# A change to a kernel

A Trainium2 kernel in raw Bass. Each change is traced through the code before it is run; then its result is given, and at the end why.

## The inputs

The reference program's inputs, by name, type and shape:

~~~text
x: float32 [625, 512]
src: int32 [20625]
dst: int32 [20625]
edge_type_4: int32 [20625]
edge_weight: float32 [20625]
L0_gnn_W_self: float32 [512, 512]
L0_gnn_b_self: float32 [512]
L0_gnn_W_rel: float32 [4, 512, 512]
L0_gnn_b_rel: float32 [4, 512]
L0_gnn_ln1_g: float32 [512]
L0_gnn_ln1_b: float32 [512]
L0_gnn_ln2_g: float32 [512]
L0_gnn_ln2_b: float32 [512]
L0_gnn_W_ffn1: float32 [512, 1024]
L0_gnn_b_ffn1: float32 [1024]
L0_gnn_W_ffn2: float32 [1024, 512]
L0_gnn_b_ffn2: float32 [512]
~~~

## The kernel

This version passes the check below. Parts that the changes do not touch are left out, as marked.

~~~python
from contextlib import ExitStack
import concourse.bass as bass
from concourse import mybir
F32 = mybir.dt.float32
F32R = mybir.dt.float32r
F16 = mybir.dt.float16
I32 = mybir.dt.int32
ALU = mybir.AluOpType
ACT = mybir.ActivationFunctionType
AX = mybir.AxisListType
P = 128
LO_SCALE = 4096.0
EPS = 1e-5
def gnn_layer(nc, x, src, dst, etype, ew, W_self, b_self, W_rel, b_rel, ln1_g, ln1_b, ln2_g, ln2_b,
              W1, b1, W2, b2, out):
    N, D = x.shape
    E = src.shape[0]
    R = W_rel.shape[0]
    F = W1.shape[1]
    KD = D // P
    KF = F // P
    NT = -(-N // P)
    NP = NT * P
    ROWS = [min(P, N - c * P) for c in range(NT)]
    SPREAD = 16
    SPANS = [[(0, m)] if m % SPREAD == 0 else [(0, m - m % SPREAD), (m - m % SPREAD, m)] for m in ROWS]
    LOADED = [16 * len(spans) for spans in SPANS]
    EK = N // 5
    ET = E // EK
    EG = 3
    EP = ET // EG
    BW = 16
    BC = BW * R
    NB = NP // BW
    HB = 4
    HC = HB * BC
    HD = HB * BW
    NQ = NB // HB
    SL = 6
    RATE = round(EK * N / E)
    LAG, LEAD = 7, 6
    WINDOW = [(max(0, RATE * j - LAG), min(BW, RATE * j + LEAD)) for j in range(SL)]
    WD = max(hi - lo for lo, hi in WINDOW)
    W0 = [min(lo, BW - WD) for lo, _ in WINDOW]
    WK = WD * R
    RING = 2 * SL
    LATE = 2 * HB
    assert EK * ET == E and EG * EP == ET and R * EK <= 512
    UC = 1024
    EARLY = 3
    FG = [(0, 3 * P), (3 * P, NP - 3 * P)]
    base = nc.sbuf_base + (-nc.sbuf_base) % 64
    def sb(name, shape, dt, kb):
        return nc.alloc_sbuf_tensor_at(name, shape, dt, offset=base + int(kb * 1024))
    wrel_hi = sb("wrel_hi", [P, R, KD, D], F32R, 0)
    wrel_lo = sb("wrel_lo", [P, R, KD, D], F32R, 32)
    wself_hi = sb("wself_hi", [P, KD, D], F32R, 64)
    wself_lo = sb("wself_lo", [P, KD, D], F32R, 72)
    x1T_hi = sb("x1T_hi", [P, KD, NP], F32R, 64)
    x1T_lo = sb("x1T_lo", [P, KD, NP], F32R, 74)
    onehot = sb("onehot", [P, RING, NP], F16, 84)
    wkey = sb("wkey", [P, RING, 2 * WK], F16, 99)
# ... lines 63 to 65 left out
    AT_hi = sb("AT_hi", [P, 2, NT, HC], F32R, 102)
    AT_lo = sb("AT_lo", [P, 2, NT, HC], F32R, 112)
# ... lines 68 to 80 left out
    wkey_3 = sb("wkey_3", [P, SL, 2 * WK], F16, 186.5)
    fields = sb("fields", [P, 4, ET + SL], F32, 191)
    iota_src = sb("iota_src", [P, NP], F16, 193.75)
    zeros = sb("zeros", [P, 64], F16, 195.125)
    ident = sb("ident", [P, P], F32, 195.25)
    ones_r = sb("ones_r", [P, P], F32R, 195.75)
    ones = ones_r[:, :].bitcast(F32)
    key_off = sb("key_off", [P, NB, 4], F32, 196.25)
    SB = 3
    slot = sb("slot", [P, SB, 4, SL], F32, 196.875)
    A_diag = sb("A_diag", [P, HD, R], F32, 197.25)
    brel_sb = sb("brel_sb", [R, D], F32, 198.25)
    tbuf = sb("tbuf", [P, D], F32, 200.25)
    D4 = sb("D4", [R, P], F32, 204.25)
    small = sb("small", [P, 160], F32, 204.75)
    away = sb("away", [P, NP], F16, 205.5)
    f_i32 = sb("f_i32", [P, NB + 8], I32, 206.75)
    raw = sb("raw", [EP, 4, EG * EK], I32, 102)
    TF = sb("TF", [EP, 4, EG * EK], F32, 108)
    w16 = sb("w16", [EP, EG * EK], F16, 114)
    iota_blk = sb("iota_blk", [P, NB], F32, 115)
    ind = sb("ind", [EP, EG, NB], F32, 115.25)
    ov = sb("ov", [EP, EG, NB], F32, 116)
# ... lines 104 to 142 left out
    gslot = small[:, 124:128]
    psA = nc.alloc_psum_tensor("psA", [P, NT, 512], F32)
    psG = nc.alloc_psum_tensor("psG", [P, 2, 512], F32)
    psX = nc.alloc_psum_tensor("psX", [P, 512], F32)
    ctx = ExitStack()
    with ctx:
        def sem(name):
            return ctx.enter_context(nc.semaphore(name))
# ... lines 151 to 153 left out
        consts_in = sem("consts_in")
# ... lines 155 to 183 left out
        hT_a = sem("hT_a")
        hT_b = sem("hT_b")
        self_ps = sem("self_ps")
        turned = sem("turned")
        xpad = sem("xpad")
        self_ev = sem("self_ev")
        gath = sem("gath")
        oh_act = sem("oh_act")
        away_in = sem("away_in")
        keq_in = sem("keq_in")
        blk_in = sem("blk_in")
        blk_used = sem("blk_used")
        gen_in = sem("gen_in")
        gen_m = sem("gen_m")
        gen_used = sem("gen_used")
        A_ps = sem("A_ps")
        A_lo_ev = sem("A_lo_ev")
        A_ev = sem("A_ev")
        AT_a = sem("AT_a")
        AT_b = sem("AT_b")
        D_m = sem("D_m")
        G_ps = sem("G_ps")
        G_a = sem("G_a")
        G_b = sem("G_b")
        D_ps = sem("D_ps")
        D_ev = sem("D_ev")
        deg_ps = sem("deg_ps")
        deg_m = sem("deg_m")
        deg_ev = sem("deg_ev")
        W_ps = sem("W_ps")
        t_out = sem("t_out")
        ln1_s = sem("ln1_s")
        ln1_v = sem("ln1_v")
        ln1_r = sem("ln1_r")
        ln1_n = sem("ln1_n")
# ... lines 219 to 222 left out
        xT_b = sem("xT_b")
# ... lines 224 to 242 left out
        U_SELF, U_REL = 2, 2 + 2 * R
# ... lines 244 to 249 left out
        NU = len(units)
        def stage_view(u):
            v = stage[:, u % 3, :]
            return v if U_REL <= u < U_W1 else v.rearrange("p (k n) -> p k n", k=2)
        def ring(b):
            i = b % 2 if b < LATE else (b - LATE) % 3
            if i == 2:
                return onehot_3[:, :, :], wkey_3[:, :, :]
            return onehot[:, i * SL:(i + 1) * SL, :], wkey[:, i * SL:(i + 1) * SL, :]
        def ring_free(eng, b):
            if b >= LATE + 3:
                eng.wait_ge(blk_used, b - 2)
            elif b == LATE + 2:
                eng.wait_ge(*split(U_REL - 1))
                eng.wait_ge(*split(U_REL - 2))
                eng.wait_ge(*split(1))
            elif b >= 2:
                eng.wait_ge(blk_used, b - 1)
        LAST_3 = max(b for b in range(LATE, NB) if (b - LATE) % 3 == 2)
        DVE_UNITS = [1] + list(range(U_REL, U_W1))
        POOL_UNITS = [u for u in range(NU) if u not in DVE_UNITS]
        def split(u):
            if u in DVE_UNITS:
                return w_lo_dve, DVE_UNITS.index(u) + 1
            return w_lo, POOL_UNITS.index(u) + 1
        def f32(ap):
            return ap.bitcast(F32)
        def G_banks(q):
            return (psG if q < NQ - 1 else psA[:, 0:2, :])[:, :, :].rearrange("p b (k n) -> p (b k) n", k=2)
        def U_bank(i):
            return psA[:, (i + 2) % NT, :]
        def self_bank(c):
            return [psX[:, :], psG[:, 1, :]][c % 2]
        def ybank(c):
            return [psG[:, 0, :], psG[:, 1, :], psX[:, :]][c % 3]
        def low_part(eng, u):
            eng.wait_ge(w_hi, u + 1)
            done = split(u)[0]
            eng.tensor_tensor(units[u][2], stage_view(u), f32(units[u][1]), ALU.subtract).then_inc(done, 1)
        def ln1_pool(c):
            g, pool, m = nc.gpsimd, nc.gpsimd, ROWS[c]
            pool.wait_ge(ln1_v, c + 1)
            g.tensor_scalar(ve1[0:m], mv1[0:m, 1:2], EPS, None, ALU.add).then_inc(ln1_s, 1)
            pool.wait_ge(ln1_s, 2 * c + 1)
            g.tensor_tensor(rs1[0:m], ve1[0:m], mhalf[0:m, 0:1], ALU.pow).then_inc(ln1_r, 1)
            pool.wait_ge(xhat_in, c + 1)
            g.tensor_tensor(tbuf[0:m, :], tbuf[0:m, :], g1_bc[0:m, :], ALU.mult).then_inc(ln1_s, 1)
            pool.wait_ge(ln1_s, 2 * c + 2)
            g.tensor_tensor(x1[0:m, c, :], tbuf[0:m, :], b1_bc[0:m, :], ALU.add).then_inc(x1_in, 1)
        def ln1_act(c):
            a, m = nc.scalar, ROWS[c]
            a.wait_ge(ln1_n, c + 1)
            a.activation(tbuf[0:m, :], tbuf[0:m, :], ACT.Identity, scale=rs1[0:m], bias=nm1[0:m]).then_inc(xhat_in, 1)
        def turn_act(c):
            a, m = nc.scalar, ROWS[c]
            a.wait_ge(xT_ps, c + 1)
            a.copy(x1T_hi[:, :, c * P:c * P + m],
                   psX[:, :].rearrange("p (k m) -> p k m", k=KD)[:, :, 0:m]).then_inc(xT_a, 1)
        @block.sync
        def _(sp):
            sp.dma_start(raw[:, 1, :], dst.rearrange("(p e) -> p e", p=EP)).then_inc(dst_in, 16)
            sp.dma_start(raw[:, 2, :], etype.rearrange("(p e) -> p e", p=EP)).then_inc(edges_in, 16)
            for c in range(NT):
                for p0, p1 in SPANS[c]:
                    sp.dma_start(h32[p0:p1, c, :], x[c * P + p0:c * P + p1, :]).then_inc(x_in[c], 16)
            for u in range(NU):
                if u == 3:
                    for buf, vec in ((bself_bc, b_self), (g1_bc, ln1_g), (b1_bc, ln1_b)):
                        row = vec.rearrange("(a d) -> a d", a=1)
                        sp.dma_start(buf[:, :], row.broadcast_to([P, D])).then_inc(consts_in, 16)
                    sp.dma_start(brel_sb[:, :], b_rel).then_inc(consts_in, 16)
                    with nc.allow_non_contiguous_dma("bias by partition"):
                        sp.dma_start(bf1, b1.rearrange("(f p) -> p f", p=P)).then_inc(consts_in, 16)
                if u >= 3:
                    sp.wait_ge(*split(u - 3))
                if u == U_REL:
                    sp.wait_ge(blk_used, LAST_3 + 1)
                sp.dma_start(stage_view(u), units[u][0]).then_inc(stage_in[u % 3], 16)
            sp.wait_ge(W_ps, NT)
            for c in range(NT):
                for p0, p1 in SPANS[c]:
                    sp.dma_start(x_again[p0:p1, c, :], x[c * P + p0:c * P + p1, :]).then_inc(late_in, 16)
            for buf, v in ((g2_bc, ln2_g), (b2_bc, ln2_b), (bf2_bc, b2)):
                sp.dma_start(buf[:, :], v.rearrange("(a d) -> a d", a=1).broadcast_to([P, D])).then_inc(late_in, 16)
            for c in range(NT):
                sp.wait_ge(y_out, c + 1)
                for p0, p1 in SPANS[c]:
                    sp.dma_start(out[c * P + p0:c * P + p1, :], ybuf[p0:p1, c % 2, :]).then_inc(out_done[c % 2], 16)
            for i in range(2):
                sp.wait_ge(out_done[i], sum(LOADED[c] for c in range(i, NT, 2)))
        @block.gpsimd
        def _(pool):
            chain = [0]
            def link(ins):
                chain[0] += 1
                ins.then_inc(pchain, 1)
                pool.wait_ge(pchain, chain[0])
            g = nc.gpsimd
            g.iota(iota_blk[:, :], [[BW, NB]], base=0, channel_multiplier=0, allow_small_or_imprecise_dtypes=True)
            g.iota(negt, [[-1, EG]], base=0, channel_multiplier=-EG, allow_small_or_imprecise_dtypes=True)
            g.memset(mhalf, -0.5)
            g.memset(ones[:, :], 1.0).then_inc(blk_iotas, 1)
            g.iota(iota_src[:, :], [[1, NP]], base=0, channel_multiplier=0, allow_small_or_imprecise_dtypes=True)
            for j in range(SL):
                g.iota(iota_win[:, j, :], [[1, WK]], base=W0[j] * R, channel_multiplier=0,
                       allow_small_or_imprecise_dtypes=True)
            link(g.memset(key_off[:, :, :], 0.0))
            g.iota(key_off[:, :, 1], [[BC, NB]], base=0, channel_multiplier=0, allow_small_or_imprecise_dtypes=True)
            link(g.memset(ident[:, :], 0.0))
            g.affine_select(out=ident[:, :], in_=ident[:, :], compare_op=ALU.not_equal, fill=1.0, base=0,
                            pattern=[[-1, P]], channel_multiplier=1)
            g.memset(zeros[:, :], 0.0).then_inc(iotas, 1)
            pool.wait_ge(xstat, 1)
            link(g.tensor_scalar(var_e, mv[:, :, 1], EPS, None, ALU.add))
            g.tensor_tensor(rstd, var_e, mhalf, ALU.pow).then_inc(xrstd, 1)
            pool.wait_ge(xnmr, 1)
            low_part(pool, 0)
            pool.wait_ge(consts_in, 16 * 5)
            for c in range(NT):
                m = ROWS[c]
                pool.wait_ge(h_act, c + 1)
                g.tensor_tensor(x1[0:m, c, :], h32[0:m, c, :], bself_bc[0:m, :], ALU.add).then_inc(h_bs, 1)
            for c in range(NT):
                m = ROWS[c]
                pool.wait_ge(h_his, c + 1)
                g.tensor_tensor(h_lo[0:m, c, :], h32[0:m, c, :], f32(h_hi[0:m, c, :]), ALU.subtract).then_inc(h_los, 1)
            for u in range(U_SELF, U_REL):
                if u == U_REL - 2:
                    pool.wait_ge(self_ps, NT)
                low_part(pool, u)
            for c in range(NT):
                ln1_pool(c)
            pool.wait_ge(W_ps, NT)
            for u in range(U_W1, NU):
                low_part(pool, u)
            pool.wait_ge(late_in, sum(LOADED) + 16 * 3)
            for c in range(NT):
                m = ROWS[c]
                pool.wait_ge(xT_ps, c + 1)
                g.tensor_tensor(x_again[0:m, c, :], x_again[0:m, c, :], b2_bc[0:m, :], ALU.add)
                g.tensor_tensor(x1[0:m, c, :], x1[0:m, c, :], bf2_bc[0:m, :], ALU.add).then_inc(x1b, 1)
            for c in range(NT):
                m, b = ROWS[c], c % 2
                pool.wait_ge(ln2_v, c + 1)
                link(g.tensor_scalar(ve2[0:m, b:b + 1], mv2[0:m, b, 1:2], EPS, None, ALU.add))
                g.tensor_tensor(rs2[0:m, b:b + 1], ve2[0:m, b:b + 1], mhalf[0:m, 0:1], ALU.pow).then_inc(ln2_r, 1)
        @block.scalar
        def _(act):
            a = nc.scalar
            act.dma_start(raw[:, 3, :], ew.bitcast(I32).rearrange("(p e) -> p e", p=EP)).then_inc(edges_in, 16)
            act.dma_start(raw[:, 0, :], src.rearrange("(p e) -> p e", p=EP)).then_inc(edges_in, 16)
            def high_part(u):
                act.wait_ge(stage_in[u % 3], 16 * (u // 3 + 1))
                if u == U_REL:
                    act.wait_ge(blk_used, NB)
                if u == U_W1:
                    act.wait_ge(G_ps, 2 * NQ)
                a.copy(units[u][1], stage_view(u)).then_inc(w_hi, 1)
            act.wait_ge(blk_iotas, 1)
            a.activation(nm1, ones[:, 0:1], ACT.Relu).then_inc(table_in, 1)
            act.wait_ge(edges_in, 16 * 3)
            a.copy(w16[:, :], raw[:, 3, :].bitcast(F32)).then_inc(w_high_in, 1)
            act.wait_ge(w_high_in, 1)
            a.copy(TF[:, 2, :], w16[:, :]).then_inc(w_high_in, 1)
            a.copy(TF[:, 0, :], raw[:, 0, :]).then_inc(srcs, 1)
            high_part(0)
            high_part(1)
            act.wait_ge(xnmr, 1)
            def h_of(c):
                m = ROWS[c]
                a.activation(h32[0:m, c, :], h32[0:m, c, :], ACT.Relu, scale=rstd[0:m, c:c + 1],
                             bias=nmr[0:m, c:c + 1]).then_inc(h_act, 1)
            def h_high(c):
                a.copy(h_hi[0:ROWS[c], c, :], h32[0:ROWS[c], c, :]).then_inc(h_his, 1)
            def hT_high(c):
                m = ROWS[c]
                act.wait_ge(hT_ps, c + 1)
                if c >= 2:
                    act.wait_ge(self_ps, c - 1)
                a.copy(hT[c % 2][:, 0, :, 0:m],
                       psG[:, 0, :].rearrange("p (k m) -> p k m", k=KD)[:, :, 0:m]).then_inc(hT_a, 1)
            def onehot_last(b):
                act.wait_ge(gath, b + 1)
                if b == 0:
                    act.wait_ge(iotas, 1)
                ring_free(act, b)
                if b >= 1:
                    act.wait_ge(oh_act, b)
                a.activation(away[0:EK, :], iota_src[0:EK, :], ACT.Abs, scale=-1.0,
                             bias=slot[0:EK, b % SB, 0, SL - 1:SL]).then_inc(away_in, 1)
                act.wait_ge(away_in, b + 1)
                a.activation(ring(b)[0][0:EK, SL - 1, :], away[0:EK, :], ACT.Relu, scale=-1.0,
                             bias=ones[0:EK, 0:1]).then_inc(oh_act, 1)
            h_of(0)
            h_of(1)
            hT_high(0)
            for c in range(2, NT):
                h_of(c)
            hT_high(1)
            onehot_last(0)
            onehot_last(1)
            high_part(U_SELF)
            act.wait_ge(h_act, NT)
            for c in range(NT):
                h_high(c)
# ... lines 455 to 459 left out
            def A_low_weights(q):
                act.wait_ge(A_ps, q + 1)
                if q >= 1:
                    act.wait_ge(AT_b, q)
                a.mul(A32[:, :, :], psA[:, :, HC:2 * HC], 1.0 / LO_SCALE).then_inc(A_lo_ev, 1)
            def A_high(q):
                act.wait_ge(A_ev, q + 1)
                if q >= 2:
                    act.wait_ge(G_ps, 2 * (q - 1))
                a.copy(AT_hi[:, q % 2, :, :], A32[:, :, :]).then_inc(AT_a, 1)
            def G_high(q, banks):
                act.wait_ge(G_ps, 2 * q + banks[-1] + 1)
                if q == 0:
                    act.wait_ge(h_bs, NT)
                    act.wait_ge(h_los, NT)
                    act.wait_ge(self_ps, NT)
                if q % 2 == 0 and q >= 2:
                    act.wait_ge(W_ps, q // 2)
                h, k0, k1 = q % 2, 2 * banks[0], 2 * banks[-1] + 2
                a.copy(G_hi[:, k0:k1, :, h * HD:(h + 1) * HD],
                       G_banks(q)[:, k0:k1, :].rearrange("p k (d r) -> p k r d", r=R)).then_inc(G_a, len(banks))
# ... lines 481 to 523 left out
            for g0, n in FG:
                for f in range(KF):
                    if i == NT:
                        turn_act(NT - 1)
                    act.wait_ge(U_ps, i + 1)
                    if i >= 2:
                        act.wait_ge(U_b, i - 1)
                    a.activation(u32[:, i % 2, 0:n], U_bank(i)[:, 0:n], ACT.Gelu,
                                 bias=bf1[:, f:f + 1]).then_inc(U_g, 1)
# ... lines 533 to 536 left out
        def _(dve):
            v = nc.vector
            chain = [0]
            def link(ins):
                chain[0] += 1
                ins.then_inc(dchain, 1)
                dve.wait_ge(dchain, chain[0])
            def firsts(q):
                return [dve.value_load(f_i32[0:1, HB * q + i:HB * q + i + 1], min_val=0, max_val=ET)
                        for i in range(HB)]
# ... lines 547 to 554 left out
            dve.wait_ge(fcnt, 1)
            v.tensor_copy(f_i32[:, 0:NB], psX[:, 0:NB]).then_inc(first_in, 1)
            v.tensor_copy(fcol[:, :], psX[:, 0:NB]).then_inc(first_in, 1)
            v.memset(fields[:, :, ET:ET + SL], -1.0)
            def row_stats(c):
                dve.wait_ge(x_in[c], LOADED[c])
                return v.bn_stats(stats[0:ROWS[c], c, :], h32[0:ROWS[c], c, :])
# ... lines 562 to 566 left out
            link(v.tensor_tensor(TF[:, 3, :], raw[:, 3, :].bitcast(F32), TF[:, 2, :], ALU.subtract))
            v.tensor_scalar(TF[:, 3, :], TF[:, 3, :], LO_SCALE, None, ALU.mult).then_inc(efields, 1)
            for c in range(1, NT):
                i = row_stats(c)
# ... lines 571 to 584 left out
            v.scalar_tensor_tensor(out=nmr, in0=mv[:, :, 0], scalar=-1.0, in1=rstd, op0=ALU.mult,
                                   op1=ALU.mult).then_inc(xnmr, 1)
            def pick(b, first):
                if b >= SB:
                    dve.wait_ge(oh_act, b - SB + 1)
                off = key_off[0:EK, b, :].unsqueeze(2).broadcast_to([EK, 4, SL])
                v.tensor_tensor(slot[0:EK, b % SB, :, :], fields[0:EK, :, bass.ds(first, SL)], off,
                                ALU.subtract).then_inc(gath, 1)
            def build(b):
                dve.wait_ge(gath, b + 1)
                f = slot[0:EK, b % SB, :, :]
                v.tensor_tensor(keq[0:EK, b % 2, :, :], iota_win[0:EK, :, :],
                                f[:, 1, :].unsqueeze(2).broadcast_to([EK, SL, WK]), ALU.is_equal).then_inc(keq_in, 1)
                ring_free(dve, b)
                if (b + 1) % HB:
                    pick(b + 1, r[(b + 1) % HB])
                oh, wk = ring(b)
                for j in range(SL - 1):
                    v.tensor_scalar(oh[0:EK, j, :], iota_src[0:EK, :], f[:, 0, j:j + 1], None, ALU.is_equal)
                dve.wait_ge(keq_in, b + 1)
                v.tensor_tensor(wk[0:EK, :, :].rearrange("e s (h n) -> e s h n", h=2),
                                keq[0:EK, b % 2, :, :].unsqueeze(2).broadcast_to([EK, SL, 2, WK]),
                                f[:, 2:4, :].rearrange("e h s -> e s h").unsqueeze(3).broadcast_to([EK, SL, 2, WK]),
                                ALU.mult).then_inc(blk_in, 1)
            def low_A(q):
                dve.wait_ge(AT_a, q + 1)
                if q >= 2:
                    dve.wait_ge(G_ps, 2 * (q - 1))
                v.tensor_tensor(AT_lo[:, q % 2, :, :], A32[:, :, :], f32(AT_hi[:, q % 2, :, :]),
                                ALU.subtract).then_inc(AT_b, 1)
            def evac_A(q):
                dve.wait_ge(A_lo_ev, q + 1)
                v.tensor_tensor(A32[:, :, :], psA[:, :, 0:HC], A32[:, :, :], ALU.add).then_inc(A_ev, 1)
            def evac_G(q, banks):
                h, k0, k1 = q % 2, 2 * banks[0], 2 * banks[-1] + 2
                dve.wait_ge(G_a, 2 * q + banks[-1] + 1)
                v.tensor_tensor(G_lo[:, k0:k1, :, h * HD:(h + 1) * HD],
                                G_banks(q)[:, k0:k1, :].rearrange("p k (d r) -> p k r d", r=R),
                                f32(G_hi[:, k0:k1, :, h * HD:(h + 1) * HD]), ALU.subtract).then_inc(G_b, len(banks))
            def evac_D(q):
                h = q % 2
                dve.wait_ge(D_ps, q + 1)
                v.tensor_tensor(A_diag[0:R, :, :], psX[0:R, 0:HC].rearrange("p (d r) -> p d r", r=R),
                                ident[0:R, 0:R].unsqueeze(1).broadcast_to([R, HD, R]), ALU.mult).then_inc(D_m, 1)
                if q % 2 == 0 and q >= 2:
                    dve.wait_ge(W_ps, q // 2)
                dve.wait_ge(D_m, q + 1)
                v.tensor_reduce(D4[:, h * HD:(h + 1) * HD], A_diag[0:R, :, :], AX.X, ALU.add).then_inc(D_ev, 1)
            def inv_deg(c):
                m = ROWS[c]
                dve.wait_ge(deg_ps, c + 1)
                v.tensor_scalar(rdeg[0:m, c:c + 1], psG[0:m, 0, 0:1], 1.0, None, ALU.max).then_inc(deg_m, 1)
                dve.wait_ge(deg_m, c + 1)
                v.reciprocal(rdeg[0:m, c:c + 1], rdeg[0:m, c:c + 1]).then_inc(deg_ev, 1)
            def ln1_a(c):
                m = ROWS[c]
                dve.wait_ge(W_ps, c + 1)
                dve.wait_ge(deg_ev, c + 1)
                if c >= 1:
                    dve.wait_ge(x1_in, c)
                v.scalar_tensor_tensor(out=tbuf[0:m, :], in0=psX[0:m, :], scalar=rdeg[0:m, c:c + 1],
                                       in1=x1[0:m, c, :], op0=ALU.mult, op1=ALU.add).then_inc(t_out, 1)
                dve.wait_ge(t_out, 2 * c + 1)
                v.bn_stats(st1[0:m], tbuf[0:m, :]).then_inc(t_out, 1)
                dve.wait_ge(t_out, 2 * c + 2)
                v.bn_aggr(mv1[0:m], st1[0:m]).then_inc(ln1_v, 1)
            def ln1_b(c):
                m = ROWS[c]
                dve.wait_ge(ln1_r, c + 1)
                v.scalar_tensor_tensor(out=nm1[0:m], in0=mv1[0:m, 0:1], scalar=-1.0, in1=rs1[0:m],
                                       op0=ALU.mult, op1=ALU.mult).then_inc(ln1_n, 1)
            def turn_low(c):
                m = ROWS[c]
                dve.wait_ge(xT_a, c + 1)
                v.tensor_tensor(x1T_lo[:, :, c * P:c * P + m],
                                psX[:, :].rearrange("p (k m) -> p k m", k=KD)[:, :, 0:m],
                                f32(x1T_hi[:, :, c * P:c * P + m]), ALU.subtract).then_inc(xT_b, 1)
            def general(q):
                with dve.If(flag > 0):
                    dve.wait_ge(blk_used, HB * (q + 1))
                    with dve.Fori(0, ET) as t:
                        v.tensor_copy(gslot[0:EK, :], fields[0:EK, :, bass.ds(t, 1)].squeeze(2)).then_inc(gen_m, 1)
                        dve.wait_ge(gen_m, t * 2 + (q * ET * 2 + 1))
                        v.tensor_scalar(gslot[0:EK, 1:2], gslot[0:EK, 1:2], float(q * HC), None,
                                        ALU.subtract).then_inc(gen_m, 1)
                        dve.wait_ge(gen_m, t * 2 + (q * ET * 2 + 2))
                        v.tensor_scalar(onehot[0:EK, 0, :], iota_src[0:EK, :], gslot[0:EK, 0:1], None, ALU.is_equal)
                        for part in range(2):
                            i = v.tensor_scalar(gkey[0:EK, part * HC:(part + 1) * HC], iota_src[0:EK, 0:HC],
                                                gslot[0:EK, 1:2], gslot[0:EK, 2 + part:3 + part],
                                                ALU.is_equal, ALU.mult)
                        i.then_inc(gen_in, 1)
                        dve.wait_ge(gen_used, t + (q * ET + 1))
            def self_low(c):
                m = ROWS[c]
                dve.wait_ge(hT_a, c + 1)
                v.tensor_tensor(hT[c % 2][:, 1, :, 0:m], psG[:, 0, :].rearrange("p (k m) -> p k m", k=KD)[:, :, 0:m],
                                f32(hT[c % 2][:, 0, :, 0:m]), ALU.subtract).then_inc(hT_b, 1)
            def self_add(c):
                m = ROWS[c]
                dve.wait_ge(self_ps, c + 1)
                dve.wait_ge(h_bs, c + 1)
                v.tensor_tensor(x1[0:m, c, :], self_bank(c)[0:m], x1[0:m, c, :], ALU.add).then_inc(self_ev, 1)
            dve.wait_ge(eT, 1)
            for b in range(2):
# ... lines 690 to 711 left out
            link(v.scalar_tensor_tensor(out=miss[:, 2, :, :], in0=from_min[:, :, :], scalar=LAG + 0.5, in1=ov[:, :, :],
                                        op0=ALU.is_gt, op1=ALU.mult))
            v.tensor_reduce(vsum, miss[:, :, :, :].rearrange("p a g b -> p (a g b)"), AX.X, ALU.add).then_inc(viol, 1)
            dve.wait_ge(vcnt, 1)
            v.tensor_copy(f_i32[:, NB:NB + 1], psG[:, 0, 0:1]).then_inc(regs_in, 1)
            dve.wait_ge(regs_in, 1)
            flag = dve.value_load(f_i32[0:1, NB:NB + 1], min_val=0, max_val=1 << 20)
# ... lines 719 to 741 left out
            v.memset(f32(x1T_hi[:, :, N:NP]), 0.0)
            v.memset(f32(x1T_lo[:, :, N:NP]), 0.0).then_inc(xpad, 1)
            general(1)
            for q in range(NQ):
                c, b = q // 2, HB * (q + 2)
                after, more = q + 1 < NQ, q + 2 < NQ
                if q % 2 == 0:
                    if more:
                        build(b)
                    evac_G(q, [0])
                    evac_A(q + 1)
                    if more:
                        build(b + 1)
                        following = firsts(q + 3)
                    if q >= 2:
                        turn_low(c - 1)
                    evac_G(q, [1])
                    low_A(q + 1)
                    evac_D(q)
                    if more:
                        build(b + 2)
                else:
                    evac_D(q)
                    evac_G(q, [0, 1])
                    if more:
                        build(b)
                        evac_A(q + 1)
                        build(b + 1)
                        if q + 3 < NQ:
                            following = firsts(q + 3)
                        inv_deg(c)
                        low_A(q + 1)
# ... lines 774 to 808 left out
            for c in range(NT):
# ... lines 810 to 816 left out
                v.scalar_tensor_tensor(out=t2buf[0:m, b, :], in0=t2buf[0:m, b, :], scalar=mv2[0:m, b, 0:1],
                                       in1=g2_bc[0:m, :], op0=ALU.subtract, op1=ALU.mult).then_inc(y_g, 1)
                dve.wait_ge(y_g, c + 1)
                dve.wait_ge(ln2_r, c + 1)
                if c >= 2:
                    dve.wait_ge(out_done[b], 16 * (c // 2))
                v.scalar_tensor_tensor(out=ybuf[0:m, b, :], in0=t2buf[0:m, b, :], scalar=rs2[0:m, b:b + 1],
                                       in1=x_again[0:m, c, :], op0=ALU.mult, op1=ALU.add).then_inc(y_out, 1)
        @block.tensor
        def _(pe):
            def mm(o, l, r, start, stop=False):
                return nc.tensor.matmul(o, l, r, start=start, stop=stop, skip_group_check=True)
            pe.wait_ge(blk_iotas, 1)
# ... lines 830 to 842 left out
            def turn_h(c):
                m = ROWS[c]
                pe.wait_ge(h_act, c + 1)
                if c >= 1:
                    pe.wait_ge(hT_b, c)
                for k in range(KD):
                    i = nc.tensor.transpose(psG[:, 0, k * P:k * P + m], h32[0:m, c, k * P:(k + 1) * P],
                                            ident[0:m, 0:m])
                i.then_inc(hT_ps, 1)
# ... lines 852 to 864 left out
            def build(q, blocks):
                for i in blocks:
                    b = HB * q + i
                    pe.wait_ge(blk_in, b + 1)
                    pe.wait_ge(oh_act, b + 1)
                    for j in range(SL):
                        oh, wk = ring(b)
                        lo, hi = WINDOW[j]
                        c0, c1 = (i * BW + lo) * R, (i * BW + hi) * R
                        keys = wk[0:EK, j, :].rearrange("e (h n) -> e h n", h=2)
                        keys = keys[:, :, (lo - W0[j]) * R:(hi - W0[j]) * R]
                        for t in range(NT):
                            o = psA[:, t, :].rearrange("p (h n) -> p h n", h=2)[:, :, c0:c1]
                            last = mm(o, oh[0:EK, j, t * P:(t + 1) * P], keys,
                                      i == 0 and j == 0, i == HB - 1 and j == SL - 1)
                    last.then_inc(blk_used, 1)
            def finish_A(q):
                with pe.If(flag > 0):
                    pe.wait_ge(gen_in, q * ET + 1)
                    general_tile(True).then_inc(gen_used, 1)
                    with pe.Fori(1, ET) as t:
                        pe.wait_ge(gen_in, t + (q * ET + 1))
                        general_tile(False).then_inc(gen_used, 1)
                mm(psA[0:64, NT - 1, 0:2], zeros[:, :], zeros[:, 0:2], False, True).then_inc(A_ps, 1)
            def general_tile(start):
                for t in range(NT):
                    i = mm(psA[:, t, :], onehot[0:EK, 0, t * P:(t + 1) * P], gkey[0:EK], start)
                return i
            def G_hi_A(q, k):
                if 1 <= q < NQ - 1:
                    pe.wait_ge(G_b, 2 * (q - 1) + k // 2 + 1)
                pe.wait_ge(AT_a, q + 1)
                o = G_banks(q)[:, k, :]
                for s in range(NT):
                    m = ROWS[s]
                    mm(o, h_hi[0:m, s, k * P:(k + 1) * P], AT_hi[0:m, q % 2, s, :], k % 2 == 0 and s == 0)
                    mm(o, h_lo[0:m, s, k * P:(k + 1) * P], AT_hi[0:m, q % 2, s, :], False)
            def G_lo_A(q, k):
                pe.wait_ge(AT_b, q + 1)
                o = G_banks(q)[:, k, :]
                for s in range(NT):
                    m = ROWS[s]
                    last = mm(o, h_hi[0:m, s, k * P:(k + 1) * P], AT_lo[0:m, q % 2, s, :], False, s == NT - 1)
                if k % 2 == 1:
                    last.then_inc(G_ps, 1)
            def degrees(q):
                pe.wait_ge(AT_b, q + 1)
                if q >= 1:
                    pe.wait_ge(D_ev, q)
                for s in range(NT):
                    m = ROWS[s]
                    mm(psX[:, 0:HC], ones_r[0:m, :], AT_hi[0:m, q % 2, s, :], s == 0)
                    i = mm(psX[:, 0:HC], ones_r[0:m, :], AT_lo[0:m, q % 2, s, :], False, s == NT - 1)
                i.then_inc(D_ps, 1)
            def turn_x1(c):
                m = ROWS[c]
                pe.wait_ge(x1_in, c + 1)
                for k in range(KD):
                    i = nc.tensor.transpose(psX[:, k * P:k * P + m], x1[0:m, c, k * P:(k + 1) * P], ident[0:m, 0:m])
                i.then_inc(xT_ps, 1)
            def ffn1_hi(i, group, tiles, start):
                g0, n = group
                f, o = i % KF, U_bank(i)[:, 0:n]
                for k in tiles:
                    w = W1_hi[:, k, f * P:(f + 1) * P]
                    mm(o, w, x1T_hi[:, k, g0:g0 + n], start and k == 0)
                    mm(o, w, x1T_lo[:, k, g0:g0 + n], False)
            def rel_product(c):
                m = ROWS[c]
                pe.wait_ge(D_ev, 2 * c + 2)
                mm(psX[0:m, :], D4[:, 0:m], brel_sb[:, :], True)
                pe.wait_ge(G_a, 4 * c + 4)
                for r in range(R):
                    if c == 0:
                        pe.wait_ge(*split(U_SELF + 2 * r + 1))
                    for k in range(KD):
                        mm(psX[0:m, :], G_hi[:, k, r, 0:m], wrel_hi[:, r, k, :], False)
                        mm(psX[0:m, :], G_hi[:, k, r, 0:m], wrel_lo[:, r, k, :], False)
                pe.wait_ge(G_b, 4 * c + 4)
                mm(psG[0:m, 0, 0:1], D4[:, 0:m], ones[0:R, 0:1], True, True).then_inc(deg_ps, 1)
                for r in range(R):
                    for k in range(KD):
                        i = mm(psX[0:m, :], G_lo[:, k, r, 0:m], wrel_hi[:, r, k, :], False,
                               r == R - 1 and k == KD - 1)
                i.then_inc(W_ps, 1)
            turn_h(0)
            turn_h(1)
            self_product(0)
            for i in range(HB):
                build(0, range(i, i + 1))
                if i == 0:
                    pe.wait_ge(viol, 1)
                    pe.wait_ge(hT_b, 2)
                    mm(psG[:, 0, 0:1], ones[0:EP, :], vsum, True, True).then_inc(vcnt, 1)
                    pe.wait_ge(regs_in, 1)
                    flag = pe.value_load(f_i32[0:1, NB:NB + 1], min_val=0, max_val=1 << 20)
# ... lines 961 to 966 left out
            for q in range(NQ):
                c, after = q // 2, q + 1 < NQ
                pe.wait_ge(A_ev, q + 1)
                if q % 2 == 0:
# ... lines 971 to 982 left out
                    for k in range(2, KD):
                        G_hi_A(q, k)
                        G_lo_A(q, k)
                        if k == 2 and q >= 2:
                            turn_x1(c - 1)
                else:
                    if after:
                        build(q + 1, range(0, 1))
                    for k in range(0, 2):
                        G_hi_A(q, k)
                    if after:
                        build(q + 1, range(1, 2))
                    if q >= 3:
                        pe.wait_ge(xT_b, c)
                    degrees(q - 1)
                    for k in range(2, KD):
                        G_hi_A(q, k)
                    for k in range(KD):
                        G_lo_A(q, k)
                    degrees(q)
                    if after:
                        build(q + 1, range(2, 4))
                        finish_A(q + 1)
                    else:
                        pe.wait_ge(w_hi, U_REL + KD - 1)
                        for f in range(EARLY):
                            ffn1_hi(f, FG[0], range(0, KD - 1), True)
                    rel_product(c)
            i = 0
            for g in range(len(FG)):
                if g == 1:
                    pe.wait_ge(xT_b, NT)
                    pe.wait_ge(xpad, 1)
                for f in range(KF):
# ... lines 1017 to 1045 left out
_INS = ["x", "src", "dst", "edge_type_4", "edge_weight", "L0_gnn_W_self", "L0_gnn_b_self", "L0_gnn_W_rel",
        "L0_gnn_b_rel", "L0_gnn_ln1_g", "L0_gnn_ln1_b", "L0_gnn_ln2_g", "L0_gnn_ln2_b", "L0_gnn_W_ffn1",
        "L0_gnn_b_ffn1", "L0_gnn_W_ffn2", "L0_gnn_b_ffn2"]
def kernel(**inputs):
# ... lines 1050 to 1054 left out
    for name in _INS:
        a = np.ascontiguousarray(inputs[name])
        arrays[f"in_{name}"] = a
        args.append(nc.dram_tensor(f"in_{name}", a.shape, mybir.dt.from_np(a.dtype), kind="ExternalInput").ap())
    shape = inputs["x"].shape
    args.append(nc.dram_tensor("out_0", shape, F32, kind="ExternalOutput").ap())
# ... lines 1061 to 1064 left out
~~~

## The check

Each version is built for the chip and then run in the instruction-level simulator with its race detector on. The run must end, and the outputs must be finite and agree with the reference within bounds. A version can fail by a data race, a semaphore race, a deadlock, NaN or inf, wrong values, a read of memory that it has not written, or a refusal by the build. The simulator fills memory that was never written with NaN and refuses most reads of bytes that still belong to an earlier tile.

## Change 1, to the kernel above

~~~diff
--- before.py
+++ after.py
@@ -47,6 +47,10 @@
     LATE = 2 * HB
     assert EK * ET == E and EG * EP == ET and R * EK <= 512
     UC = 1024
+    OW = N + 1
+    OS = OW + 1
+    SUMS = OS - 1 - (NT - 1) * P
+    assert OW % 2 == 0 and OS <= NP
     EARLY = 3
     FG = [(0, 3 * P), (3 * P, NP - 3 * P)]
     base = nc.sbuf_base + (-nc.sbuf_base) % 64
@@ -88,10 +92,9 @@
     key_off = sb("key_off", [P, NB, 4], F32, 196.25)
     SB = 3
     slot = sb("slot", [P, SB, 4, SL], F32, 196.875)
-    A_diag = sb("A_diag", [P, HD, R], F32, 197.25)
-    brel_sb = sb("brel_sb", [R, D], F32, 198.25)
+    D8 = sb("D8", [2 * R, 2, P], F32, 197.25)
+    brel_sb = sb("brel_sb", [2 * R, D], F32, 198.25)
     tbuf = sb("tbuf", [P, D], F32, 200.25)
-    D4 = sb("D4", [R, P], F32, 204.25)
     small = sb("small", [P, 160], F32, 204.75)
     away = sb("away", [P, NP], F16, 205.5)
     f_i32 = sb("f_i32", [P, NB + 8], I32, 206.75)
@@ -190,6 +193,7 @@
         gath = sem("gath")
         oh_act = sem("oh_act")
         away_in = sem("away_in")
+        third = sem("third")
         keq_in = sem("keq_in")
         blk_in = sem("blk_in")
         blk_used = sem("blk_used")
@@ -201,12 +205,10 @@
         A_ev = sem("A_ev")
         AT_a = sem("AT_a")
         AT_b = sem("AT_b")
-        D_m = sem("D_m")
         G_ps = sem("G_ps")
         G_a = sem("G_a")
         G_b = sem("G_b")
-        D_ps = sem("D_ps")
-        D_ev = sem("D_ev")
+        D_in = sem("D_in")
         deg_ps = sem("deg_ps")
         deg_m = sem("deg_m")
         deg_ev = sem("deg_ev")
@@ -312,12 +314,31 @@
             for c in range(NT):
                 for p0, p1 in SPANS[c]:
                     sp.dma_start(h32[p0:p1, c, :], x[c * P + p0:c * P + p1, :]).then_inc(x_in[c], 16)
+            def sums_by_relation(q):
+                if q >= 4:
+                    sp.wait_ge(W_ps, q // 2 - 1)
+                sp.wait_ge(AT_a, q + 1)
+                sp.wait_ge(AT_b, q + 1)
+                with nc.allow_non_contiguous_dma("one row to one partition by relation"):
+                    for part, half in enumerate((AT_hi, AT_lo)):
+                        row = f32(half[SUMS:SUMS + 1, q % 2, NT - 1, :]).rearrange("p (d r) -> p r d", r=R)
+                        for r in range(R):
+                            k = part * R + r
+                            sp.dma_start(D8[k:k + 1, q // 2 % 2, q % 2 * HD:(q % 2 + 1) * HD],
+                                         row[:, r, :]).then_inc(D_in, 16)
             for u in range(NU):
+                if u == U_REL:
+                    for q in range(NQ - 2):
+                        sums_by_relation(q)
+                if u == U_REL + 2:
+                    for q in range(NQ - 2, NQ):
+                        sums_by_relation(q)
                 if u == 3:
                     for buf, vec in ((bself_bc, b_self), (g1_bc, ln1_g), (b1_bc, ln1_b)):
                         row = vec.rearrange("(a d) -> a d", a=1)
                         sp.dma_start(buf[:, :], row.broadcast_to([P, D])).then_inc(consts_in, 16)
-                    sp.dma_start(brel_sb[:, :], b_rel).then_inc(consts_in, 16)
+                    for part in range(2):
+                        sp.dma_start(brel_sb[part * R:(part + 1) * R, :], b_rel).then_inc(consts_in, 16)
                     with nc.allow_non_contiguous_dma("bias by partition"):
                         sp.dma_start(bf1, b1.rearrange("(f p) -> p f", p=P)).then_inc(consts_in, 16)
                 if u >= 3:
@@ -358,13 +379,15 @@
             link(g.memset(ident[:, :], 0.0))
             g.affine_select(out=ident[:, :], in_=ident[:, :], compare_op=ALU.not_equal, fill=1.0, base=0,
                             pattern=[[-1, P]], channel_multiplier=1)
+            link(g.memset(onehot[:, :, OW:NP], 0.0))
+            g.memset(onehot[:, :, OS - 1:OS], 1.0)
             g.memset(zeros[:, :], 0.0).then_inc(iotas, 1)
             pool.wait_ge(xstat, 1)
             link(g.tensor_scalar(var_e, mv[:, :, 1], EPS, None, ALU.add))
             g.tensor_tensor(rstd, var_e, mhalf, ALU.pow).then_inc(xrstd, 1)
             pool.wait_ge(xnmr, 1)
             low_part(pool, 0)
-            pool.wait_ge(consts_in, 16 * 5)
+            pool.wait_ge(consts_in, 16 * 6)
             for c in range(NT):
                 m = ROWS[c]
                 pool.wait_ge(h_act, c + 1)
@@ -435,10 +458,10 @@
                 ring_free(act, b)
                 if b >= 1:
                     act.wait_ge(oh_act, b)
-                a.activation(away[0:EK, :], iota_src[0:EK, :], ACT.Abs, scale=-1.0,
+                a.activation(away[0:EK, 0:OW], iota_src[0:EK, 0:OW], ACT.Abs, scale=-1.0,
                              bias=slot[0:EK, b % SB, 0, SL - 1:SL]).then_inc(away_in, 1)
                 act.wait_ge(away_in, b + 1)
-                a.activation(ring(b)[0][0:EK, SL - 1, :], away[0:EK, :], ACT.Relu, scale=-1.0,
+                a.activation(ring(b)[0][0:EK, SL - 1, 0:OW], away[0:EK, 0:OW], ACT.Relu, scale=-1.0,
                              bias=ones[0:EK, 0:1]).then_inc(oh_act, 1)
             h_of(0)
             h_of(1)
@@ -599,8 +622,12 @@
                 if (b + 1) % HB:
                     pick(b + 1, r[(b + 1) % HB])
                 oh, wk = ring(b)
+                if b == LATE + 2:
+                    v.memset(oh[0:EK, :, OW:NP], 0.0).then_inc(third, 1)
+                    dve.wait_ge(third, 1)
+                    v.memset(oh[0:EK, :, OS - 1:OS], 1.0)
                 for j in range(SL - 1):
-                    v.tensor_scalar(oh[0:EK, j, :], iota_src[0:EK, :], f[:, 0, j:j + 1], None, ALU.is_equal)
+                    v.tensor_scalar(oh[0:EK, j, 0:OW], iota_src[0:EK, 0:OW], f[:, 0, j:j + 1], None, ALU.is_equal)
                 dve.wait_ge(keq_in, b + 1)
                 v.tensor_tensor(wk[0:EK, :, :].rearrange("e s (h n) -> e s h n", h=2),
                                 keq[0:EK, b % 2, :, :].unsqueeze(2).broadcast_to([EK, SL, 2, WK]),
@@ -621,15 +648,6 @@
                 v.tensor_tensor(G_lo[:, k0:k1, :, h * HD:(h + 1) * HD],
                                 G_banks(q)[:, k0:k1, :].rearrange("p k (d r) -> p k r d", r=R),
                                 f32(G_hi[:, k0:k1, :, h * HD:(h + 1) * HD]), ALU.subtract).then_inc(G_b, len(banks))
-            def evac_D(q):
-                h = q % 2
-                dve.wait_ge(D_ps, q + 1)
-                v.tensor_tensor(A_diag[0:R, :, :], psX[0:R, 0:HC].rearrange("p (d r) -> p d r", r=R),
-                                ident[0:R, 0:R].unsqueeze(1).broadcast_to([R, HD, R]), ALU.mult).then_inc(D_m, 1)
-                if q % 2 == 0 and q >= 2:
-                    dve.wait_ge(W_ps, q // 2)
-                dve.wait_ge(D_m, q + 1)
-                v.tensor_reduce(D4[:, h * HD:(h + 1) * HD], A_diag[0:R, :, :], AX.X, ALU.add).then_inc(D_ev, 1)
             def inv_deg(c):
                 m = ROWS[c]
                 dve.wait_ge(deg_ps, c + 1)
@@ -668,7 +686,8 @@
                         v.tensor_scalar(gslot[0:EK, 1:2], gslot[0:EK, 1:2], float(q * HC), None,
                                         ALU.subtract).then_inc(gen_m, 1)
                         dve.wait_ge(gen_m, t * 2 + (q * ET * 2 + 2))
-                        v.tensor_scalar(onehot[0:EK, 0, :], iota_src[0:EK, :], gslot[0:EK, 0:1], None, ALU.is_equal)
+                        v.tensor_scalar(onehot[0:EK, 0, 0:OW], iota_src[0:EK, 0:OW], gslot[0:EK, 0:1], None,
+                                        ALU.is_equal)
                         for part in range(2):
                             i = v.tensor_scalar(gkey[0:EK, part * HC:(part + 1) * HC], iota_src[0:EK, 0:HC],
                                                 gslot[0:EK, 1:2], gslot[0:EK, 2 + part:3 + part],
@@ -757,11 +776,9 @@
                         turn_low(c - 1)
                     evac_G(q, [1])
                     low_A(q + 1)
-                    evac_D(q)
                     if more:
                         build(b + 2)
                 else:
-                    evac_D(q)
                     evac_G(q, [0, 1])
                     if more:
                         build(b)
@@ -907,15 +924,6 @@
                     last = mm(o, h_hi[0:m, s, k * P:(k + 1) * P], AT_lo[0:m, q % 2, s, :], False, s == NT - 1)
                 if k % 2 == 1:
                     last.then_inc(G_ps, 1)
-            def degrees(q):
-                pe.wait_ge(AT_b, q + 1)
-                if q >= 1:
-                    pe.wait_ge(D_ev, q)
-                for s in range(NT):
-                    m = ROWS[s]
-                    mm(psX[:, 0:HC], ones_r[0:m, :], AT_hi[0:m, q % 2, s, :], s == 0)
-                    i = mm(psX[:, 0:HC], ones_r[0:m, :], AT_lo[0:m, q % 2, s, :], False, s == NT - 1)
-                i.then_inc(D_ps, 1)
             def turn_x1(c):
                 m = ROWS[c]
                 pe.wait_ge(x1_in, c + 1)
@@ -931,8 +939,10 @@
                     mm(o, w, x1T_lo[:, k, g0:g0 + n], False)
             def rel_product(c):
                 m = ROWS[c]
-                pe.wait_ge(D_ev, 2 * c + 2)
-                mm(psX[0:m, :], D4[:, 0:m], brel_sb[:, :], True)
+                if c >= 1:
+                    pe.wait_ge(xT_b, c)
+                pe.wait_ge(D_in, 16 * 2 * R * (2 * c + 2))
+                mm(psX[0:m, :], D8[:, c % 2, 0:m], brel_sb[:, :], True)
                 pe.wait_ge(G_a, 4 * c + 4)
                 for r in range(R):
                     if c == 0:
@@ -941,7 +951,7 @@
                         mm(psX[0:m, :], G_hi[:, k, r, 0:m], wrel_hi[:, r, k, :], False)
                         mm(psX[0:m, :], G_hi[:, k, r, 0:m], wrel_lo[:, r, k, :], False)
                 pe.wait_ge(G_b, 4 * c + 4)
-                mm(psG[0:m, 0, 0:1], D4[:, 0:m], ones[0:R, 0:1], True, True).then_inc(deg_ps, 1)
+                mm(psG[0:m, 0, 0:1], D8[:, c % 2, 0:m], ones[0:2 * R, 0:1], True, True).then_inc(deg_ps, 1)
                 for r in range(R):
                     for k in range(KD):
                         i = mm(psX[0:m, :], G_lo[:, k, r, 0:m], wrel_hi[:, r, k, :], False,
@@ -992,14 +1002,10 @@
                         G_hi_A(q, k)
                     if after:
                         build(q + 1, range(1, 2))
-                    if q >= 3:
-                        pe.wait_ge(xT_b, c)
-                    degrees(q - 1)
                     for k in range(2, KD):
                         G_hi_A(q, k)
                     for k in range(KD):
                         G_lo_A(q, k)
-                    degrees(q)
                     if after:
                         build(q + 1, range(2, 4))
                         finish_A(q + 1)
~~~

### Trace

1. Hunks in order.
- Constants OW = N+1, OS = OW+1, SUMS = OS-1-(NT-1)*P.
- A_diag and D4 go. D8 [2R,2,P] F32 is at 197.25 and brel_sb becomes [2R,D].
- Semaphore third is new. D_m, D_ps and D_ev go, and D_in is new.
- SP gets sums_by_relation: 2R row DMAs per q from AT_hi/AT_lo into D8. They are issued before u == U_REL (q up to NQ-3) and before u == U_REL+2 (the last two).
- brel_sb is loaded twice, and the Pool count goes from 5 to 6.
- Pool memsets onehot columns OW:NP to 0 and column OW to 1.
- ACT and DVE one-hot writes shrink to 0:OW. DVE fills the third ring's columns at b == LATE+2.
- evac_D and degrees go. The general path writes 0:OW.
- rel_product waits on xT_b and D_in and uses D8. The PE loop loses both degrees calls and the xT_b wait.

2. Sizes. AT_hi takes 10 KB for [2,NT,HC] F32, and psA, psG and psX together suggest NT=5. So HC=256, R=4, HD=64, NP=640, NQ=10, NB=40. The brel_sb spacing gives D=512, KD=4. D8 is 2*128*4 = 1024 B, ending exactly at brel_sb (198.25). brel_sb keeps 2 KB per partition. U_REL=10.

3. Is the new row right? Column OW = N+1 is 1 for every edge slot, so psA row SUMS = N+1-512 of tile 4 sums the keys over all edges. G_hi_A and G_lo_A use only rows 0:m with m = N-512, and SUMS = m+1, so the products do not see it. Padded slots have key -1 less an offset, which matches no window, so they add zero. Low and high parts land in D8 rows 4..7 and 0..3 against a duplicated brel_sb, and `ones[0:2 * R, 0:1]` adds them for the degree. Values agree.

4. Are columns OW:NP written before PE reads them? For rings 0 and 1, Pool's linked memset and the 1.0 memset precede `zeros` with iotas. ACT waits iotas before onehot_last(0), and PE waits oh_act. Each Q7 core works its share in order, so the increment on zeros covers its predecessor. For ring 2, b=10 is the first use. DVE passes ring_free, memsets, waits third, memsets 1.0, and then raises blk_in later in its queue. ACT's write to 0:OW does not overlap. The general path reuses onehot slot 0, whose tail columns persist. Covered.

5. consts_in: three vectors, two brel halves and bf1 make 6*16. The count matches the Pool wait.

6. D8 reuse. sums(4) writes half 0, last read by rel_product(0), and waits W_ps 1. sums(8) waits W_ps 3, and rel_product(2) was the reader. Both matmuls on D8 precede the W_ps increment. Covered.

7. Can D_in 256 in rel_product(0) be met by increments of q=2? sums(2) waits AT_b 3, raised by low_A(2). On DVE at q=1 that follows `inv_deg(c)`, which waits deg_ps 1, and PE raises that after its D_in wait. The same holds for c=1..3, and after q=9 nothing else increments. No semaphore race.

8. Does SP hang? sums(0..7) sit before the load of unit 10. They need AT up to 8 and W_ps up to 2, and rel_product(0) and (1) need only units up to 9, already loaded. sums(8) and sums(9) come before unit 12 and need AT 10 and W_ps 3. PE waits w_hi 13 only at q=9, after A of 9 exists. A hang would need ACT to place high_part(12) ahead of A_high(9), and that order is in left-out lines. The printed lines show no cycle.

9. psX. The waits removed on PE were AT_b, D_ev and xT_b. rel_product(c) now holds xT_b c for c >= 1, which turn_low(c-1) raises after its psX read. For c=0 it holds D_in, after AT_b 2 from low_A(1). That is later on DVE than self_add if, as seems so, self_add is before the loop (self_product is partly left out).

10. Who protects the AT rows while SP's DMAs read them? This is a new asynchronous reader. The DMA for q reads `half[SUMS:SUMS + 1, q % 2, NT - 1, :]` after AT_a q+1 and AT_b q+1. The same slot is overwritten by A_high(q+2) and low_A(q+2). Their waits are unchanged: A_high has `act.wait_ge(A_ev, q + 1)` and `act.wait_ge(G_ps, 2 * (q - 1))`. Neither mentions D_in, whose only waiter anywhere is rel_product.

Odd q, say 1: A_high(3) needs A_ev 4, hence A_ps 4 from finish_A(3) in PE's q=2 trip. That follows rel_product(0), which waited D_in 256. Ordered.

Even q, say 0, for AT_lo: low_A(2) follows inv_deg(0), which needs deg_ps 1, after D_in 256. Ordered.

Even q, for AT_hi: A_high(2) needs A_ev 3, from evac_A(2), which sits before inv_deg(0) on DVE. evac_A(2) needs A_lo_ev 3, from A_ps 3. PE raises A_ps 3 in finish_A(2) at q=1, and `rel_product(c)` follows it. G_ps 2 is the product of q=0, a PE matter. So A_high(2) can write AT_hi[:, 0, 4, :] with the q=0 row DMAs not known complete.

11. Could ACT's unseen order close it? ln1_act(0) needs ln1_a(0), which needs deg_ev 1 from inv_deg(0). The printed DVE order puts low_A(2) right behind inv_deg(0), and low_A(2) needs AT_a 3. Unless ln1_a(0) sat before inv_deg, where its own deg_ev wait would hang, ACT cannot have passed ln1_act(0) first. G_high(2) waits W_ps 1 but needs G_ps from products that read A_high(2). D_in is new, so no unchanged line waits on it. SP's own queue gives nothing either: the Trainium skill's page on DMA says the only ordering available is the completion semaphore at its full count.

12. Middle trip: q=4 is read by SP after W_ps 1 and AT_b 5. A_high(6) in PE's q=5 trip comes before rel_product(2), the wait for D_in 768. Same gap. Last: q=6 against A_high(8). q=8 has no successor. In time the DMA usually has a whole q trip to finish, so values would probably be right, but no semaphore chain says so.

13. Weighing. Values, space, counts, D8 reuse and initialisation hold. The gap in step 10 recurs for q=0, 2, 4, 6: a DMA read of row SUMS of AT_hi against the ACT copy two groups later, unordered on every schedule. A hang depends on unseen placement and is less likely. The forecast is a data race on AT_hi reported by the detector.

Verdict before the run: it fails with a data race (chance of passing: 17 in 100).

### Result

The version failed with a data race.

~~~text
RaceCondition: Single-core race (core 0)
WRITE(AT_hi_60) without proper synchronization with prior op READ(AT_hi_60) that updates D_in to 16, but this WRITE only waited on D_in >= 0. The prior op is SDMA packets on HWDGE queue of SP (qSPDynamicHW) engines 0,1,2,3,4,5,6,7,8,9,10,11,12,13,14,15 (#24 on engine 0).
Prior Instruction I-150 :  SP DMACopy wait:S[AT_b]>=1 out=[dt.float32@D8_84_set:[[256, 1], [1, 64], [1, 1]]] in=[dt.float32@AT_hi_60_set+292864:[[2560, 1], [4, 64], [1, 1]]] queue=qSPDynamicHW mode=Copy oob_is_err=True cce_op=AluOpType.bypass single_packet=False ant_dge_precooked=False  update:S[D_in]+=16
Current Instruction I-609 : ACT TensorCopy wait:S[G_ps]>=2 out=[dt.float32r@AT_hi_60_set:[[2560, 128], [1, 1280]]] in=[dt.float32@A32_62_set:[[1280, 128], [1, 1280]]]  update:S[AT_a]++1
~~~

## Trying a fix

Step 10 found this: I-150 is the AT_hi read of `sums_by_relation(0)`, I-609 is `A_high(2)`, which waited on G_ps 2 and D_in 0. ACT needs completion of group q-2, counted by parity, since group q-1 may also be incrementing D_in. `high_part(U_W1)` likely needs it too.

~~~diff
--- before.py
+++ after.py
@@ -209,5 +209,5 @@
         G_a = sem("G_a")
         G_b = sem("G_b")
-        D_in = sem("D_in")
+        D_in = [sem("D_in0"), sem("D_in1")]
         deg_ps = sem("deg_ps")
         deg_m = sem("deg_m")
@@ -326,5 +326,5 @@
                             k = part * R + r
                             sp.dma_start(D8[k:k + 1, q // 2 % 2, q % 2 * HD:(q % 2 + 1) * HD],
-                                         row[:, r, :]).then_inc(D_in, 16)
+                                         row[:, r, :]).then_inc(D_in[q % 2], 16)
             for u in range(NU):
                 if u == U_REL:
@@ -428,4 +428,6 @@
                 if u == U_W1:
                     act.wait_ge(G_ps, 2 * NQ)
+                    for half in range(2):
+                        act.wait_ge(D_in[half], 16 * 2 * R * (NQ // 2))
                 a.copy(units[u][1], stage_view(u)).then_inc(w_hi, 1)
             act.wait_ge(blk_iotas, 1)
@@ -490,4 +492,5 @@
                 if q >= 2:
                     act.wait_ge(G_ps, 2 * (q - 1))
+                    act.wait_ge(D_in[q % 2], 16 * 2 * R * (q // 2))
                 a.copy(AT_hi[:, q % 2, :, :], A32[:, :, :]).then_inc(AT_a, 1)
             def G_high(q, banks):
@@ -942,5 +945,6 @@
                 if c >= 1:
                     pe.wait_ge(xT_b, c)
-                pe.wait_ge(D_in, 16 * 2 * R * (2 * c + 2))
+                for half in range(2):
+                    pe.wait_ge(D_in[half], 16 * 2 * R * (c + 1))
                 mm(psX[0:m, :], D8[:, c % 2, 0:m], brel_sb[:, :], True)
                 pe.wait_ge(G_a, 4 * c + 4)
~~~

`A_high(q)` now waits for every row DMA of its own slot, and `low_A(q)` inherits that through AT_a. The next increments of the same parity need AT_a q+1, so no count can be met early. One semaphore is added. The risk is a cycle through unseen ACT placement, but I-150 already ran before I-609, which speaks against one at q=2. A second hidden race in left-out lines remains possible. Chance of passing: 77 in 100.

The patched version passed the check.

The run confirms that the patch cures the fault: the check passes, and SP still gathers the sums (not run on a chip). ACT gives up some freedom to run ahead of the row DMAs. The same parity wait in `evac_A(q)`, before its `A_ev` increment, would also order `A_high(q)`. The wait in `high_part(U_W1)` rests on a guess at left-out buffer placement and may be more order than needed. No run tested that hunk alone.

## Why change 1 failed

The deciding rule is the one that the Trainium skill's DMA page gives: a DMA is known finished at its full completion count, and here no wait of `A_high(2)` led to that count. Before the change the printed readers of `AT_hi` were PE's matmuls and `low_A` on DVE. PE's order before `finish_A(q)`, DVE's order before `evac_A(q)`, and the waits on `A_ev` and `G_ps` protected the slot.

On a chip a late DMA could carry sums of group 2 into `D8` for group 0, giving a wrong bias term and degree. Nothing forbids that, though usual timing probably hides it; not run.

The trace in hindsight. The forecast before the first run was right. Step 10 decided it, and its pair is the one named: the q=0 row read against `A_high(2)`. The sizes of step 2 were inferred, and the message bears out those of `AT_hi` (it says nothing of D or KD): row step 2560 = 2·5·256, 64 elements at step 4, so HD=64 and R=4.

Step 10 placed `finish_A(3)` in left-out PE lines. The odd case closes anyway, since the printed `evac_A(3)` follows `inv_deg(0)` on DVE. Step 9 guessed where `self_add` sits, and steps 8 and 11 touched unseen ACT order. The patched version keeps SP's placement of the sums and its run ends, so the hang doubt of step 8 is settled in the simulator. Step 12's later pairs (q=4, q=6) are likely the same fault, not named by the message.

To carry over. When a change adds an SP DMA that reads a buffer which a compute engine writes again, check that the next writer is ordered after that DMA's completion, by its own wait for the full count or through a chain of waits on other engines. If DMAs of both slots share one semaphore, check that the other slot's increments cannot fill the count.
